# A change to a kernel

A Trainium2 kernel in raw Bass for eight cores. Each change is traced through the code before it is run; then its result is given, and at the end why.

## The inputs

From the reference program:

~~~python
kernel_name = 'mk_decoder_preln_d1_seqx_r2_6950f6'
~~~

The reference program's inputs, by name, type and shape, before any split over the cores:

~~~text
x: float32 [16, 100, 512]
ctx_1024: float32 [16, 722, 512]
L0_attn_qkv_w: float32 [1536, 512]
L0_attn_qkv_b: float32 [1536]
L0_attn_out_w: float32 [512, 512]
L0_attn_out_b: float32 [512]
L0_attn_decay_alpha: float32 [16]
L0_xattn_W_qkv: float32 [512, 1536]
L0_xattn_W_proj: float32 [512, 512]
L0_xattn_b_proj: float32 [512]
L0_ffn_router_w: float32 [16, 512]
L0_ffn_router_b: float32 [16]
L0_ffn_expert_w: float32 [16, 512, 512]
~~~

## The kernel

This version passes the check below. Parts that the changes do not touch are left out, as marked.

~~~python
from contextlib import ExitStack
import concourse.bass as bass
from concourse import mybir
F32 = mybir.dt.float32
F16 = mybir.dt.float16
ALU = mybir.AluOpType
ACT = mybir.ActivationFunctionType
AX = mybir.AxisListType
P = 128
NCORES = 8
B, T, D = 16, 100, 512
LB = B // NCORES
NTK = LB * T
S = 722
H, HD = 16, 32
E = 16
KD = D // P
HB = P // HD
NC = -(-S // P)
CS = [min(P, S - c * P) for c in range(NC)]
SH = S // 2
VW = 2 * HD + 1
NU = LB * KD
NSTEP = NU * NC
SROWS = 3 * HD
PADQ = P - T
WS = 64.0
SCALE = float(HD) ** -0.5
LN_EPS = 1e-5
EPS = 1e-10
BIG = 3.0e38
PR = 4
PV_LAG = PR - 1
NRAW = 4
ESLOTS = 7
BANKS = 8
WARM_UP = 20
IDLE_PRODUCTS = 3
PIECES = [("qkv", 0, KD), ("qkv", 1, KD), ("qkv", 2, KD), ("ctx0", 0, KD // 2), ("ctx0", 1, KD // 2), ("xqkv", 1, KD),
          ("xqkv", 2, KD), ("wo", 0, KD), ("xqkv", 0, KD), ("ctx1", 0, KD // 2), ("ctx1", 1, KD // 2), ("wp", 0, KD)]
PIECES += [("expert", e, KD) for e in range(E)]
CHUNKS = [(i, kd) for i, (_, _, n) in enumerate(PIECES) for kd in range(n)]
PIECE = {(name, k): i for i, (name, k, _) in enumerate(PIECES)}
def chunks_to(piece):
    return sum(n for _, _, n in PIECES[:piece + 1])
def chunks_of(piece):
    return range(chunks_to(piece) - PIECES[piece][2], chunks_to(piece))
NH = 7
STEPS = [(u, c) for u in range(NU) for c in range(NC)]
STD_AT, NORM_AT, TURN_AT, ROUTE_AT = (5, 2), (5, 3), (5, 4), (6, 0)
def after(step, n):
    return STEPS[STEPS.index(step) + n]
IDLE_AT = ((5, 1), (5, 2), (5, 3))
POINTS = [f"M{j}" for j in range(HB + 1)] + STEPS
DEALT = [
    ("M0", 2, [("K", 4, 0), ("K", 4, 1)]),
    ("M4", 1, [("K", 5, 0)]),
    ((0, 0), 2, [("K", 5, 1), ("V", 1, 0), ("K", 6, 0), ("K", 6, 1), ("K", 7, 0), ("K", 7, 1)]),
    ((2, 0), 3, [("V", 1, 1), ("V", 1, 2), ("V", 1, 3), ("V", 1, 4), ("V", 1, 5)]), ((4, 3), KD, [("X", 0)]),
    (TURN_AT, 1, [("T", 0)]), (ROUTE_AT, 1, [("R", 0)]), ((6, 1), 2, [("E", 0), ("E", 1), ("E", 2)]),
    ((7, 1), 1, [("G", 0), ("I", 0)]), ((7, 3), 2, [("E", 3)]),
]
FILL_AT = {}
for _point, _units in (
        ("F1", [("K", 0, 0), ("K", 0, 1)]), ("F2", [("K", 1, 0)]), ("F3", [("K", 1, 1)]), ("F4", [("V", 0, 0)]),
        ("F5", [("V", 0, 1)]), ("F6", [("V", 0, 2)]), ("F7", [("V", 0, 3)]), ("F8", [("V", 0, 4), ("K", 2, 0)]),
        ("F9", [("K", 2, 1)]), ("F10", [("K", 3, 0), ("K", 3, 1), ("V", 0, 5)])):
    FILL_AT[_point] = [(unit, 0, 1) for unit in _units]
for _first, _parts, _units in DEALT:
    _i = POINTS.index(_first)
    for _k, _unit in enumerate(_units):
        for _part in range(_parts):
            FILL_AT.setdefault(POINTS[_i + _k * _parts + _part], []).append((_unit, _part, _parts))
for _point, _units in (
        ("tail1", [("E", 4)]), ("tail2", [("X", 1)]), ("tail3", [("E", 5)]), ("tail4", [("T", 1), ("E", 6)]),
        ("tail5", [("R", 1)]), ("tail6", [("G", 1), ("I", 1)])):
    FILL_AT[_point] = [(unit, 0, 1) for unit in _units]
EVACUATE_AT = {}
for _point, _units in FILL_AT.items():
    for _unit, _part, _parts in _units:
        if _part == _parts - 1:
            _at = (POINTS + ["tail1"])[POINTS.index(_point) + 1] if _point in POINTS else _point
            EVACUATE_AT.setdefault(_at, []).append(_unit)
FILL = [unit for units in FILL_AT.values() for unit, part, _ in units if part == 0]
FILL_NO = {unit: i for i, unit in enumerate(FILL)}
TURNED = [u for u in FILL if u[0] in "KVT"]
LATER = [u for u in FILL if u[0] != "E"]
SPLIT_AT = {}
ON_POOL = {i for i, (piece, _) in enumerate(CHUNKS) if PIECES[piece][0].startswith("ctx")}
for _unit, _piece in enumerate([PIECE["wp", 0]] + [PIECE["expert", e] for e in range(NH)]):
    for _c, _chunk in zip((2, 3, 4, 5) if _unit == KD else (1, 3, 4, 5), chunks_of(_piece)):
        SPLIT_AT.setdefault((_unit, _c), []).append(_chunk)
HALF_BANKS = (2, 3, 4, 5, 6, 7, 2)
FULL = list(range(NH, E))
EBANKS = (0, 4, 6, 2)
def decoder_layer(nc, x_in, ctx_in, qkv_w, out_w, xqkv_w, xproj_w, router_w, expert_w, qk_bias, row_bias, decay,
                  ident_in, dist_in, ones_in, y_out):
    gate_dram = nc.dram_tensor("gate_scratch", [LB, E, T], F32, kind="Internal").ap()
    with ExitStack() as stack:
        base = -(-nc.sbuf_base // 64) * 64
        room = nc.sbuf_usable_end - base - 128
        stack.enter_context(nc.sbuf_tensor("slab", [P, room], mybir.dt.uint8))
        cursor = [base]
        def at(name, shape, dt):
            n = mybir.dt.size(dt)
            for s in shape[1:]:
                n *= s
            t = nc.alloc_sbuf_tensor_at(name, shape, dt, offset=cursor[0])
            cursor[0] += -(-n // 32) * 32
            assert cursor[0] <= base + room, (name, cursor[0] - base - room)
            return t
        def pair(name, shape):
            return at(name + "_hi", shape, F16), at(name + "_lo", shape, F16)
        def ring(name, n, shape, dt):
            return [at(f"{name}{i}", shape, dt) for i in range(n)]
        def sem(name):
            return stack.enter_context(nc.semaphore(name))
        ident = at("ident", [P, P], F32)
        rows = at("rows", [T, 3 * D + E], F32)
        vb_row, ob_row, pb_row = (rows[:, i * D:(i + 1) * D] for i in range(3))
        rb_row = rows[:, 3 * D:3 * D + E]
        decay_row = at("decay_row", [T, H], F32)
        qkb_col = at("qkb_col", [P, 2 * KD], F32)
        X = at("X", [T, LB, D], F32)
        xn = ring("xn", LB, [T, D], F32)
        x2e = xn
        nT_hi, nT_lo = pair("nT", [P, KD, NTK])
        attT_hi, attT_lo = pair("attT", [P, KD, NTK])
        qx_hi, qx_lo = pair("qx", [P, KD, NTK])
        router_raw = at("router_raw", [P, KD, E], F32)
        rT_hi, rT_lo = pair("rT", [P, KD, E])
        eps_col = at("eps_col", [P, 1], F32)
        stats, mv = at("stats", [T, LB, 6], F32), at("mv", [T, LB, 2], F32)
        log_var, rstd, shift = (at(n, [T, LB], F32) for n in ("log_var", "rstd", "shift"))
        softplus = at("softplus", [T, 3, H], F32)
        sm_max, sm_sum = ring("sm_max", LB, [T, H], F32), ring("sm_sum", LB, [T, H], F32)
        negm = at("negm", [T, LB * H], F32)
        att2 = ring("att2", 2, [T, HB, HD], F32)
        av_hi, av_lo = at("av_hi", [T, HB, HD], F32), at("av_lo", [T, HB, HD], F32)
        rden = at("rden", [T, HB], F32)
        lg, rep = (at(n, [T, LB, E + 2], F32) for n in ("lg", "rep"))
        top8 = at("top8", [T, LB, 8], F32)
        mask, ex, gate = (at(n, [T, LB, E], F32) for n in ("mask", "ex", "gate"))
        gsum = at("gsum", [T, LB, 8], F32)
        gateT = ring("gateT", LB, [E, T], F32)
        raw = ring("raw", NRAW, [P, KD * D], F32)
        wop_hi, wop_lo = pair("wop", [P, KD, D])
        ew = [None] * ESLOTS
        first = cursor[0]
        wqkv_hi, wqkv_lo = pair("wqkv", [P, 3, KD, D])
        end = cursor[0]
        cursor[0] = first
        ctx_hi, ctx_lo = [None] * LB, [None] * LB
        ctx_hi[1], ctx_lo[1] = pair("ctx1", [P, KD, S])
        gateB = at("gateB", [P, E, NTK], F32)
        assert cursor[0] <= end
        cursor[0] = first
        ew[5] = pair("ew5", [P, KD, D])
        plain = ring("plain", 2, [P, KD, T], F32)
        assert cursor[0] <= first + 2 * KD * S * 2
        cursor[0] = end
        wx, VA = [None] * 3, [None] * LB
        for i, old in enumerate(("wx0", "ctx0", "wx1", "VA0", "wx2")):
            first = cursor[0]
            ew[i] = pair(f"ew{i}", [P, KD, D])
            end = cursor[0]
            if old == "VA0":
                plain += [at(f"plain{k}", [P, KD, T], F32) for k in (2, 3)]
            cursor[0] = first
            if old == "ctx0":
                ctx_hi[0], ctx_lo[0] = pair("ctx0", [P, KD, S])
            elif old == "VA0":
                VA[0] = at("VA0", [P, NC, H, VW], F16)
            else:
                wx[int(old[2])] = pair(old, [P, KD, D])
            cursor[0] = max(cursor[0], end)
        first = cursor[0]
        k_hi, k_lo = pair("k", [P, 4, S])
        end = cursor[0]
        cursor[0] = first
        acc = at("acc", [P, KD, NTK], F32)
        tmp = ring("tmp", 2, [P, KD, NTK], F32)
        assert cursor[0] <= end
        cursor[0] = end
        first = cursor[0]
        VA[1] = at("VA1", [P, NC, H, VW], F16)
        keys_place = cursor[0]
        KS = ring("KS", 2, [SROWS + 1, HB, 2, S], F16)
        QS = at("QS", [SROWS + 1, HB, KD, NTK], F16)
        P32 = ring("P32", PR, [P, HB * T], F32)
        P_hi, P_lo = ring("P_hi", PR, [P, HB * T + PADQ], F16), ring("P_lo", PR, [P, HB * T + PADQ], F16)
        end = cursor[0]
        cursor[0] = keys_place
        ew[6] = pair("ew6", [P, KD, D])
        plain += [at(f"plain{k}", [P, KD, T], F32) for k in (4, 5)]
        assert cursor[0] <= keys_place + 2 * HB * S * 2
        cursor[0] = first
        kbd = at("kbd", [P, KD, LB, HB, T], F32)
        qT = at("qT", [P, KD, NTK], F32)
        probs = ring("probs", LB, [T, KD, HB * T], F32)
        pT = ring("pT", LB, [T, KD, HB * T], F32)
        decay_bias = at("decay_bias", [T, KD, HB * T], F32)
        V1 = ring("V1", LB, [T, D], F32)
        neg_dist = at("neg_dist", [T, T], F32)
        assert cursor[0] <= end
        cursor[0] = end
        psum = stack.enter_context(nc.psum_tensor("psum", [P, BANKS, 512], F32))
        x_ld, ident_ld, rows_ld, qkb_ld, dist_ld, router_ld = (
            sem(f"{n}_ld") for n in ("x", "ident", "rows", "qkb", "dist", "router"))
        decay_ld = sem("decay_ld")
        first_ld = sem("first_ld")
        raw_ld = [sem(f"raw_ld{i}") for i in range(NRAW)]
        split_hi, split_lo, split_lo_pool, router_split = (
            sem(n) for n in ("split_hi", "split_lo", "split_lo_pool", "router_split"))
        zeros_set, eps_set, kbd_set, pad_set = (sem(f"{n}_set") for n in ("zeros", "eps", "kbd", "pad"))
        sp_dve, sp_act, decay_set = sem("sp_dve"), sem("sp_act"), sem("decay_set")
        class Norm:
            def __init__(self, n):
                self.bn, self.var, self.log, self.rec, self.shift, self.xn, self.tr, self.hi, self.lo, self.bias = (
                    sem(f"ln{n}_{s}") for s in ("bn", "var", "log", "rec", "shift", "xn", "tr", "hi", "lo", "bias"))
        ln1, ln2, ln3 = Norm(1), Norm(2), Norm(3)
        ln1_xn1, k_ev, k_ev2 = sem("ln1_xn1"), sem("k_ev"), sem("k_ev2")
        qk_mm, qk_ev, v_mm, v_ev = sem("qk_mm"), sem("qk_ev"), sem("v_mm"), sem("v_ev")
        s1_mm, s1_t, s1_max, s1_exp, s1_rec, s1_nrm = (
            sem(f"s1_{n}") for n in ("mm", "t", "max", "exp", "rec", "nrm"))
        pT_tr, pT_ev, o1_mm, o1_hi, o1_lo = sem("pT_tr"), sem("pT_ev"), sem("o1_mm"), sem("o1_hi"), sem("o1_lo")
        out_mm, res1, q_mm, q_hi, q_lo = sem("out_mm"), sem("res1"), sem("q_mm"), sem("q_hi"), sem("q_lo")
        fill_mm, fill_hi, fill_free, plain_ev = sem("fill_mm"), sem("fill_hi"), sem("fill_free"), sem("plain_ev")
        ones_ld, qs_ld = sem("ones_ld"), sem("qs_ld")
        ks_ld = [sem(f"ks_ld{p}") for p in range(NU // 2)]
        max_mm, max_rd, max_tr, max_ev = sem("max_mm"), sem("max_rd"), sem("max_tr"), sem("max_ev")
        st_mm, p_exp, p_los, pv_mm = sem("st_mm"), sem("p_exp"), sem("p_los"), sem("pv_mm")
        nrm, att_rd, at_tr, at_hi, at_lo = sem("nrm"), sem("att_rd"), sem("at_tr"), sem("at_hi"), sem("at_lo")
        lg_set, top_dve, lg_exp, x2e_set = (sem(n) for n in ("lg_set", "top_dve", "lg_exp", "x2e_set"))
        gate_out, gate_ld = sem("gate_out"), [[sem(f"gate_ld{b}_{part}") for part in range(2)] for b in range(LB)]
        half_mm, half_mul, plain_mul = sem("half_mm"), sem("half_mul"), sem("plain_mul")
        e_mm, e_mul, e_add, y_st = sem("e_mm"), sem("e_mul"), sem("e_add"), sem("y_st")
        STACK_DMAS = 3
        TOP_STEPS = 16
        def need(eng, s, v):
            if v > 0:
                eng.wait_ge(s, v)
        def filled(eng, unit):
            if unit[0] == "E":
                eng.wait_ge(plain_ev, unit[1] + 1)
            else:
                eng.wait_ge(fill_free, LATER.index(unit) + 1)
        def is_split(eng, piece, kd=None):
            kd = PIECES[piece][2] - 1 if kd is None else kd
            chunks = range(chunks_to(piece - 1) + kd + 1)
            mine = [c for c in chunks if CHUNKS[c][0] == piece]
            if any(c in ON_POOL for c in mine):
                eng.wait_ge(split_lo_pool, sum(c in ON_POOL for c in chunks))
            if any(c not in ON_POOL for c in mine):
                eng.wait_ge(split_lo, sum(c not in ON_POOL for c in chunks))
        def expert_read(eng, e):
            if e < NH:
                eng.wait_ge(half_mm, e + 1)
            else:
                eng.wait_ge(e_mm, e - NH + 1)
        def add_no(e, b=None):
            return b * NH + e if e < NH else (LB - 1) * NH + e
        def normalisation(eng, st, b):
            if st is ln1 and b == 1:
                eng.wait_ge(ln1_xn1, 1)
            else:
                eng.wait_ge(st.xn, b + 1)
        def keys_stacked(eng):
            for p in (NU // 2 - 2, NU // 2 - 1):
                eng.wait_ge(ks_ld[p], 16 * STACK_DMAS)
        def raw_of(piece):
            n = PIECES[piece][2]
            w = S if n < KD else D
            return raw[piece % NRAW][:, 0:n * w].rearrange("p (k n) -> p k n", k=n)
        def split_of(piece):
            name, k, n = PIECES[piece]
            if name == "qkv":
                return wqkv_hi[:, k], wqkv_lo[:, k]
            if name == "xqkv":
                return wx[k][0][:], wx[k][1][:]
            if name == "expert":
                return ew[k % ESLOTS][0][:], ew[k % ESLOTS][1][:]
            if name in ("wo", "wp"):
                return wop_hi[:], wop_lo[:]
            b = int(name[-1])
            return ctx_hi[b][:, k * n:(k + 1) * n, :], ctx_lo[b][:, k * n:(k + 1) * n, :]
# ... lines 287 to 304 left out
        def first_of_engine(chunk):
            return not any((c in ON_POOL) == (chunk in ON_POOL) for c in chunks_of(CHUNKS[chunk][0]) if c < chunk)
        def weight_scale(piece):
            return 1.0 if PIECES[piece][0].startswith("ctx") else WS
        def split3(hi_a, lo_a, hi_b, lo_b):
            return ((hi_a, hi_b), (hi_a, lo_b), (lo_a, hi_b))
        def bank(i, n=P, cols=512):
            return psum[0:n, i, 0:cols]
        def blocks(i, n=P, k=KD, width=P):
            return psum[0:n, i, 0:k * width].rearrange("p (k w) -> p k w", w=width)
        def tokens(b):
            return slice(b * T, b * T + T)
        def fill_bank(unit):
            return FILL_NO[unit] % 2
        def score_bank(m, f2):
            return (4, 6, 2, 4)[m] + f2
        def turn_bank(m, f2):
            return (6, 2, 4, 6)[m] + f2
        ATTEND_BANK, OUT_BANK, LN2_BANK, Q_BANKS, WARM_UP_BANK = 2, 4, 6, (2, 3, 4, 5), 7
        def max_bank(h):
            return (2, 4, 6, 2)[h] if h < HB else 2
# ... lines 326 to 328 left out
            def load(piece):
                if piece >= NRAW:
                    is_split(sp, piece - NRAW)
                name, k, n = PIECES[piece]
                src = {"qkv": qkv_w, "xqkv": xqkv_w, "expert": expert_w, "wo": out_w, "wp": xproj_w,
                       "ctx0": ctx_in[0], "ctx1": ctx_in[1]}[name]
                src = src[k] if name in ("qkv", "xqkv", "expert") else src
                if name.startswith("ctx"):
                    src = src[:, k * n:(k + 1) * n, :]
                sp.dma_start(raw_of(piece), src).then_inc(raw_ld[piece % NRAW], 16)
# ... lines 339 to 352 left out
            def stack_queries():
                for r, part in enumerate((qx_hi, qx_lo, qx_hi)):
                    sp.dma_start(QS[HD * r:HD * r + HD, :, :, :], part[:]).then_inc(qs_ld, 16)
            def stack_keys(p):
                filled(sp, ("K", 2 * p + 1, 1))
                if p >= 2:
                    sp.wait_ge(st_mm, (2 * p - 2) * NC)
                two = slice(2 * p % 4, 2 * p % 4 + 2)
                for r, part in enumerate((k_hi, k_hi, k_lo)):
                    sp.dma_start(KS[p % 2][HD * r:HD * r + HD, :, :, :], part[:, two, :]).then_inc(ks_ld[p], 16)
# ... lines 363 to 372 left out
            def load_next():
                if nxt[0] < len(PIECES):
                    load(nxt[0])
                    nxt[0] += 1
            def send_gates(b):
                filled(sp, ("G", b))
                sp.dma_start(gate_dram[b], gateT[b][:]).then_inc(gate_out, 16)
                sp.wait_ge(gate_out, 16 * (b + 1))
                for part in range(2):
                    es = slice(part * NH, NH if part == 0 else E)
                    sp.dma_start(gateB[:, es, tokens(b)],
                                 gate_dram[b][es, :].partition_broadcast(P)).then_inc(gate_ld[b][part], 16)
# ... lines 385 to 409 left out
            def add_bias(st, b, bias):
                normalisation(pool, st, b)
                pool.tensor_tensor(X[:, b, :], X[:, b, :], bias, ALU.add).then_inc(st.bias, 1)
            def scale_probs(m):
                b, hf = m // 2, m % 2
                pool.wait_ge(s1_rec, m + 1)
                heads = slice(hf * H // 2, (hf + 1) * H // 2)
                pr = probs[b][:].rearrange("q f (j k) -> q (f j) k", j=HB)[:, heads, :]
                pool.tensor_tensor(pr, pr, sm_sum[b][:, heads].unsqueeze(2).to_broadcast([T, H // 2, T]),
                                   ALU.mult).then_inc(s1_nrm, 1)
            def split(chunk):
                piece, kd = CHUNKS[chunk]
                if chunk not in ON_POOL:
                    return
                if first_of_engine(chunk):
                    split_place_free(pool, piece)
                pool.wait_ge(split_hi, chunk + 1)
                hi, lo = split_of(piece)
                pool.tensor_tensor(lo[:, kd, :], raw_of(piece)[:, kd, :], hi[:, kd, :],
                                   ALU.subtract).then_inc(split_lo_pool, 1)
# ... lines 430 to 449 left out
            def add_parts(u):
                pool.wait_ge(nrm, 3 * u + 3)
                need(pool, at_tr, u - 1)
                pool.tensor_tensor(att2[u % 2][:], av_hi[:], av_lo[:], ALU.add).then_inc(att_rd, 1)
# ... lines 454 to 465 left out
            def add_expert(i, cols):
                need(pool, e_add, i)
                a = acc[:, :, cols]
                t = tmp[i % 2][:, :, 0:cols.stop - cols.start]
                pool.tensor_tensor(a, a, t, ALU.add).then_inc(e_add, 1)
# ... lines 471 to 489 left out
            def split(chunk):
                piece, kd = CHUNKS[chunk]
                if chunk == 0:
                    act.wait_ge(first_ld, 16)
                elif kd == 0 or chunk == KD // 2:
                    act.wait_ge(raw_ld[piece % NRAW], 16 * (piece // NRAW + 1))
                if kd == 0:
                    split_place_free(act, piece)
                last = act.activation(split_of(piece)[0][:, kd, :], raw_of(piece)[:, kd, :], ACT.Copy,
                                      scale=weight_scale(piece))
                last.then_inc(split_hi, 1)
            def split_piece(name, k=0):
                for chunk in chunks_of(PIECE[name, k]):
                    split(chunk)
            def inverse_std(st, b):
                act.wait_ge(st.var, b + 1)
                act.activation(log_var[:, b:b + 1], mv[:, b, 1:2], ACT.Ln, bias=eps_col[0:T, 0:1]).then_inc(st.log, 1)
                act.wait_ge(st.log, b + 1)
                act.activation(rstd[:, b:b + 1], log_var[:, b:b + 1], ACT.Exp, scale=-0.5).then_inc(st.rec, 1)
            def normalised(st, b):
                act.wait_ge(st.shift, b + 1)
                act.activation(xn[b][:], X[:, b, :], ACT.Identity, bias=shift[:, b:b + 1],
                               scale=rstd[:, b:b + 1]).then_inc(st.xn, 1)
            def turned_hi(st, b, bk):
                act.wait_ge(st.tr, b + 1)
                act.activation(nT_hi[:, :, tokens(b)], blocks(bk, width=T), ACT.Copy).then_inc(st.hi, 1)
# ... lines 516 to 531 left out
            def qk_out(i):
                act.wait_ge(qk_mm, i + 1)
                src = psum[:, 4 + i % 4, 0:NTK]
                if i < KD:
                    act.activation(qT[:, i, :], src, ACT.Identity, bias=qkb_col[:, i:i + 1],
                                   scale=1.0 / WS).then_inc(qk_ev, 1)
                    return
                for j in range(HB // 2):
                    r = slice(HD * j, HD * j + HD)
                    last = act.activation(kbd[r, i - KD, :, j, :], src[r, :].rearrange("p (b t) -> p b t", b=LB),
                                          ACT.Identity, bias=qkb_col[r, i:i + 1], scale=1.0 / WS)
                last.then_inc(k_ev, 1)
# ... lines 544 to 556 left out
            def exponentials(m):
                b, hf = m // 2, m % 2
                act.wait_ge(s1_max, m + 1)
                for h in range(hf * H // 2, (hf + 1) * H // 2):
                    pr = probs[b][:, h // HB, (h % HB) * T:(h % HB + 1) * T]
                    last = act.activation(pr, pr, ACT.Exp, bias=sm_max[b][:, h:h + 1], accum_out=sm_sum[b][:, h:h + 1])
                last.then_inc(s1_exp, 1)
            def turned_probs(m):
                b, hf = m // 2, m % 2
                for f2 in range(2):
                    act.wait_ge(pT_tr, 2 * m + f2 + 1)
                    act.activation(pT[b][:, 2 * hf + f2, :], bank(turn_bank(m, f2), T, HB * T),
                                   ACT.Copy).then_inc(pT_ev, 1)
            def attended_hi(b):
                act.wait_ge(o1_mm, b + 1)
                act.activation(attT_hi[:, :, tokens(b)], blocks(ATTEND_BANK + b, width=T), ACT.Copy).then_inc(o1_hi, 1)
# ... lines 573 to 633 left out
            def max_out(u):
                b, f = u // KD, u % KD
                act.wait_ge(max_tr, u + 1)
                act.activation(QS[SROWS:SROWS + 1, :, f, tokens(b)],
                               psum[SROWS:SROWS + 1, 2, 0:HB * T].rearrange("o (j t) -> o j t", j=HB),
                               ACT.Copy).then_inc(max_ev, 1)
            def attended_again_hi(u):
                b, f = u // KD, u % KD
                act.wait_ge(at_tr, u + 1)
                act.activation(attT_hi[:, f, tokens(b)], psum[:, 6 + u % 2, 300:300 + T], ACT.Copy).then_inc(at_hi, 1)
            def gate_exp(b):
                act.wait_ge(top_dve, b * TOP_STEPS + 2)
                act.activation(ex[:, b, :], ex[:, b, :], ACT.Exp).then_inc(lg_exp, 1)
# ... lines 647 to 680 left out
            def split(chunk):
                piece, kd = CHUNKS[chunk]
                if chunk in ON_POOL:
                    return
                if first_of_engine(chunk):
                    split_place_free(dve, piece)
                dve.wait_ge(split_hi, chunk + 1)
                hi, lo = split_of(piece)
                dve.scalar_tensor_tensor(out=lo[:, kd, :], in0=raw_of(piece)[:, kd, :], scalar=weight_scale(piece),
                                         in1=hi[:, kd, :], op0=ALU.mult, op1=ALU.subtract).then_inc(split_lo, 1)
            def split_piece(name, k=0):
                for chunk in chunks_of(PIECE[name, k]):
                    split(chunk)
            def statistics(st, b):
                dve.bn_stats(stats[:, b, :], X[:, b, :]).then_inc(st.bn, 1)
                dve.wait_ge(st.bn, b + 1)
                dve.bn_aggr(mv[:, b, :], stats[:, b, :]).then_inc(st.var, 1)
            def scale_shift(st, b):
                dve.wait_ge(st.rec, b + 1)
                dve.scalar_tensor_tensor(out=shift[:, b:b + 1], in0=mv[:, b, 0:1], scalar=-1.0, in1=rstd[:, b:b + 1],
                                         op0=ALU.mult, op1=ALU.mult).then_inc(st.shift, 1)
            def turned_lo(st, b, bk):
                dve.wait_ge(st.hi, b + 1)
                dve.scalar_tensor_tensor(out=nT_lo[:, :, tokens(b)], in0=blocks(bk, width=T), scalar=1.0,
                                         in1=nT_hi[:, :, tokens(b)], op0=ALU.mult, op1=ALU.subtract).then_inc(st.lo, 1)
# ... lines 706 to 731 left out
            def keys_out(i):
                dve.wait_ge(qk_mm, i + 1)
                for j in range(HB // 2, HB):
                    r = slice(HD * j, HD * j + HD)
                    last = dve.tensor_scalar(kbd[r, i - KD, :, j, :],
                                             psum[r, 4 + i % 4, 0:NTK].rearrange("p (b t) -> p b t", b=LB), 1.0 / WS,
                                             qkb_col[r, i:i + 1], ALU.mult, ALU.add)
                last.then_inc(k_ev2, 1)
            def v_out(b):
                dve.wait_ge(v_mm, b + 1)
                dve.scalar_tensor_tensor(out=V1[b][:], in0=bank(b, T), scalar=1.0 / WS, in1=vb_row, op0=ALU.mult,
                                         op1=ALU.add).then_inc(v_ev, 1)
            dve.wait_ge(rows_ld, 16)
            def half(hf):
                return slice(hf * H // 2, (hf + 1) * H // 2)
            def by_head(b):
                return probs[b][:].rearrange("q f (j k) -> q (f j) k", j=HB)
            def logits(m):
                b, hf = m // 2, m % 2
                dve.wait_ge(s1_mm, m + 1)
                f, bk = slice(2 * hf, 2 * hf + 2), score_bank(m, 0)
                dve.scalar_tensor_tensor(out=probs[b][:, f, :], in0=psum[0:T, bk:bk + 2, 0:HB * T], scalar=SCALE,
                                         in1=decay_bias[:, f, :], op0=ALU.mult, op1=ALU.add).then_inc(s1_t, 1)
                dve.wait_ge(s1_t, m + 1)
                dve.tensor_reduce(sm_max[b][:, half(hf)], by_head(b)[:, half(hf), :], AX.X, ALU.max,
                                  negate=True).then_inc(s1_max, 1)
            def invert_sums(m):
                b, hf = m // 2, m % 2
                dve.wait_ge(s1_exp, m + 1)
                dve.reciprocal(sm_sum[b][:, half(hf)], sm_sum[b][:, half(hf)]).then_inc(s1_rec, 1)
            def attended_lo(b):
                dve.wait_ge(o1_hi, b + 1)
                dve.scalar_tensor_tensor(out=attT_lo[:, :, tokens(b)], in0=blocks(ATTEND_BANK + b, width=T), scalar=1.0,
                                         in1=attT_hi[:, :, tokens(b)], op0=ALU.mult, op1=ALU.subtract).then_inc(o1_lo, 1)
            def residual(b, src, bias, done):
                dve.wait_ge(bias, b + 1)
                dve.scalar_tensor_tensor(out=X[:, b, :], in0=src, scalar=1.0 / WS, in1=X[:, b, :], op0=ALU.mult,
                                         op1=ALU.add).then_inc(done, 1)
                dve.wait_ge(done, b + 1)
# ... lines 771 to 877 left out
            def maximum(h):
                dve.wait_ge(max_mm, h + 1)
                bk = max_bank(h)
                dve.tensor_reduce(negm[:, h:h + 1], psum[0:T, bk:bk + 2, 0:SH], AX.XY, ALU.max,
                                  negate=True).then_inc(max_rd, 1)
            def normalise(u):
                pv = psum[0:T, 6 + u % 2, 0:HB * VW].rearrange("q (j w) -> q j w", w=VW)
                dve.wait_ge(pv_mm, (u + 1) * NC)
                need(dve, att_rd, u)
                dve.reciprocal(rden[:].unsqueeze(2), pv[:, :, HD:HD + 1]).then_inc(nrm, 1)
                dve.wait_ge(nrm, 3 * u + 1)
                scale = rden[:].unsqueeze(2).to_broadcast([T, HB, HD])
                dve.tensor_tensor(av_hi[:], pv[:, :, 0:HD], scale, ALU.mult).then_inc(nrm, 1)
                dve.tensor_tensor(av_lo[:], pv[:, :, HD + 1:VW], scale, ALU.mult).then_inc(nrm, 1)
            def attended_again_lo(u):
                b, f = u // KD, u % KD
                dve.wait_ge(at_hi, u + 1)
                dve.scalar_tensor_tensor(out=attT_lo[:, f, tokens(b)], in0=psum[:, 6 + u % 2, 300:300 + T], scalar=1.0,
                                         in1=attT_hi[:, f, tokens(b)], op0=ALU.mult, op1=ALU.subtract).then_inc(at_lo, 1)
            chained = [0]
            def chain(ins):
                chained[0] += 1
                ins.then_inc(top_dve, 1)
                dve.wait_ge(top_dve, chained[0])
            def share(b, i):
                return gsum[:, b, i:i + 1].to_broadcast([T, E])
            def largest_logits(b):
                lg_b = lg[:, b, 0:E]
                filled(dve, ("R", b))
                chain(dve.max(top8[:, b, :], lg[:, b, :]))
                chain(dve.tensor_tensor(ex[:, b, :], lg_b, top8[:, b, 2:3].to_broadcast([T, E]), ALU.subtract))
                chain(dve.match_replace(rep[:, b, :], top8[:, b, :], lg[:, b, :], -BIG))
                chain(dve.tensor_tensor(mask[:, b, :], rep[:, b, 0:E], lg_b, ALU.not_equal))
            def router_softmax(b):
                ex_b = ex[:, b, :]
                dve.wait_ge(lg_exp, b + 1)
                chain(dve.tensor_reduce(gsum[:, b, 0:1], ex_b, AX.X, ALU.add))
                chain(dve.reciprocal(gsum[:, b, 1:2], gsum[:, b, 0:1]))
                chain(dve.tensor_tensor(ex_b, ex_b, share(b, 1), ALU.mult))
                chain(dve.tensor_tensor(ex_b, ex_b, mask[:, b, :], ALU.mult))
                chain(dve.tensor_reduce(gsum[:, b, 2:3], ex_b, AX.X, ALU.add))
            def gates(b):
                ex_b = ex[:, b, :]
                chain(dve.tensor_scalar(gsum[:, b, 2:3], gsum[:, b, 2:3], EPS, None, ALU.add))
                chain(dve.reciprocal(gsum[:, b, 3:4], gsum[:, b, 2:3]))
                chain(dve.tensor_tensor(ex_b, ex_b, share(b, 3), ALU.mult))
                chain(dve.tensor_reduce(gsum[:, b, 4:5], ex_b, AX.X, ALU.add))
                chain(dve.tensor_scalar(gsum[:, b, 5:6], gsum[:, b, 4:5], EPS, WS, ALU.max, ALU.mult))
                chain(dve.reciprocal(gsum[:, b, 6:7], gsum[:, b, 5:6]))
                chain(dve.tensor_tensor(gate[:, b, :], ex_b, share(b, 6), ALU.mult))
            def residual_with_router(b):
                dve.tensor_scalar(gsum[:, b, 5:6], gsum[:, b, 4:5], EPS, None, ALU.mult).then_inc(x2e_set, 1)
                dve.wait_ge(x2e_set, 2 * b + 1)
                dve.tensor_scalar(x2e[b][:], X[:, b, :], gsum[:, b, 5:6], None, ALU.add).then_inc(x2e_set, 1)
# ... lines 932 to 997 left out
            def product(dst, stationary, moving, arrive=None, part=0, parts=1):
                n = 0
                for kd in range(KD):
                    if arrive is not None and n * parts // (3 * KD) == part:
                        arrive(kd)
                    for a, b in split3(*stationary(kd), *moving(kd)):
                        if n * parts // (3 * KD) == part:
                            mm = pe.matmul(dst, a, b, start=(n == 0), stop=(n == 3 * KD - 1), skip_group_check=parts > 1)
                        n += 1
                return mm
            def transposes(dst, src):
                for kd in range(KD):
                    last = pe.transpose(dst[:, kd, 0:T], src[0:T, kd * P:kd * P + P], ident[0:T, 0:T])
                return last
            def turn_tokens(st, b, bk):
                normalisation(pe, st, b)
                transposes(blocks(bk, width=T), xn[b]).then_inc(st.tr, 1)
            def arriving(name, k=0):
                return lambda kd: is_split(pe, PIECE[name, k], kd)
            def keep_warm(bk, operand, n):
                for _ in range(n):
                    pe.matmul(bank(bk, P, 2 * NTK), operand[:, 0, 0:P], operand[:, 0:2, :], start=True, stop=True)
# ... lines 1020 to 1031 left out
            def values(b):
                product(bank(b, T), lambda kd: (nT_hi[:, kd, tokens(b)], nT_lo[:, kd, tokens(b)]),
                        lambda kd: (wqkv_hi[:, 2, kd, :], wqkv_lo[:, 2, kd, :]),
                        arriving("qkv", 2) if b == 0 else None).then_inc(v_mm, 1)
            def scores(m):
                b, hf = m // 2, m % 2
                for f2 in range(2):
                    f = 2 * hf + f2
                    mm = pe.matmul(bank(score_bank(m, f2), T, HB * T), qT[:, f, tokens(b)],
                                   kbd[:, f, b, :, :].rearrange("p j t -> p (j t)"), start=True, stop=True)
                mm.then_inc(s1_mm, 1)
            def turn_probs(m):
                b, hf = m // 2, m % 2
                pe.wait_ge(s1_nrm, m + 1)
                pe.wait_ge(s1_t, min(m + 2, 4))
                need(pe, pT_ev, 2 if m == 3 else 0)
                for f2 in range(2):
                    for j in range(HB):
                        tr = pe.transpose(psum[0:T, turn_bank(m, f2), j * T:j * T + T],
                                          probs[b][:, 2 * hf + f2, j * T:j * T + T], ident[0:T, 0:T])
                    tr.then_inc(pT_tr, 1)
            def attend(b):
                pe.wait_ge(pT_ev, 4 * b + 4)
                pe.wait_ge(v_ev, b + 1)
                for f in range(KD):
                    for j in range(HB):
                        h = f * HB + j
                        mm = pe.matmul(psum[HD * j:HD * j + HD, ATTEND_BANK + b, f * T:f * T + T],
                                       V1[b][:, h * HD:h * HD + HD], pT[b][:, f, j * T:j * T + T], start=True, stop=True)
                mm.then_inc(o1_mm, 1)
            def project_out(b):
                pe.wait_ge(o1_lo, b + 1)
                pe.wait_ge(pT_ev, 6)
                product(bank(OUT_BANK + b, T), lambda kd: (attT_hi[:, kd, tokens(b)], attT_lo[:, kd, tokens(b)]),
                        lambda kd: (wop_hi[:, kd, :], wop_lo[:, kd, :]),
                        arriving("wo") if b == 0 else None).then_inc(out_mm, 1)
            def expert(e, dst, cols, half_done=None, part=0, parts=1):
                hi, lo = ew[e % ESLOTS]
                mm = None
                for nb in range(KD):
                    if nb * parts // KD != part:
                        continue
                    n = slice(nb * P, nb * P + P)
                    mm = product(dst(nb), lambda kd: (hi[:, kd, n], lo[:, kd, n]),
                                 lambda kd: (nT_hi[:, kd, cols], nT_lo[:, kd, cols]))
                    if half_done is not None and nb == KD // 2 - 1:
                        mm.then_inc(half_done, 1)
                return mm
# ... lines 1080 to 1168 left out
            def scores_for_max(h):
                u = h // HB
                b, f, j = u // KD, u % KD, h % HB
                if j == 0:
                    pe.wait_ge(ks_ld[u // 2], 16 * STACK_DMAS)
                need(pe, max_rd, h if h >= HB else h - HB + 2)
                need(pe, max_ev, u)
                for i in range(2):
                    mm = pe.matmul(bank(max_bank(h) + i, T, SH), QS[0:SROWS, j, f, tokens(b)],
                                   KS[u // 2 % 2][0:SROWS, j, u % 2, SH * i:SH * i + SH], start=True, stop=True)
                mm.then_inc(max_mm, 1)
            def turn_max(u):
                pe.wait_ge(max_rd, (u + 1) * HB)
                for j in range(HB):
                    mm = pe.matmul(psum[SROWS:SROWS + 1, 2, j * T:j * T + T], negm[:, u * HB + j:u * HB + j + 1],
                                   ident[0:T, 0:T], start=True, stop=True)
                mm.then_inc(max_tr, 1)
# ... lines 1186 to 1203 left out
            def turn_attended(u):
                pe.wait_ge(att_rd, u + 1)
                pe.transpose(psum[:, 6 + u % 2, 300:300 + T], att2[u % 2][:].rearrange("q j d -> q (j d)"),
                             ident[0:T, 0:T]).then_inc(at_tr, 1)
# ... lines 1208 to 1264 left out
def kernel(x, ctx_1024, L0_attn_qkv_w, L0_attn_qkv_b, L0_attn_out_w, L0_attn_out_b, L0_attn_decay_alpha,
# ... lines 1266 to 1269 left out
    def whole(a):
        return np.ascontiguousarray(np.asarray(a))
    def by_rows(w, parts=1):
        w = np.asarray(w).reshape(KD, P, parts, -1).transpose(2, 1, 0, 3)
        return whole(w if parts > 1 else w[0])
    def repeated(a, n):
        return np.broadcast_to(np.asarray(a), (n,) + np.asarray(a).shape)
    def heads_inside(w):
        return np.asarray(w).reshape(D, KD, HB, HD).transpose(0, 1, 3, 2).reshape(D, D)
# ... lines 1279 to 1300 left out
    a = {n: nc.dram_tensor(n, v.shape, mybir.dt.from_np(v.dtype), kind="ExternalInput").ap() for n, v in maps[0].items()}
    y = nc.dram_tensor("y", (P, KD, NTK), F32, kind="ExternalOutput").ap()
# ... lines 1303 to 1308 left out
~~~

## The check

Each version is built for the chip and then run in the instruction-level simulator with its race detector on. The run must end, and the outputs must be finite and agree with the reference within bounds. A version can fail by a data race, a semaphore race, a deadlock, NaN or inf, wrong values, a read of memory that it has not written, or a refusal by the build. The simulator fills memory that was never written with NaN and refuses most reads of bytes that still belong to an earlier tile.

## Change 1, to the kernel above

~~~diff
--- before.py
+++ after.py
@@ -55,8 +55,9 @@
 DEALT = [
     ("M0", 2, [("K", 4, 0), ("K", 4, 1)]),
     ("M4", 1, [("K", 5, 0)]),
-    ((0, 0), 2, [("K", 5, 1), ("V", 1, 0), ("K", 6, 0), ("K", 6, 1), ("K", 7, 0), ("K", 7, 1)]),
-    ((2, 0), 3, [("V", 1, 1), ("V", 1, 2), ("V", 1, 3), ("V", 1, 4), ("V", 1, 5)]), ((4, 3), KD, [("X", 0)]),
+    ((0, 0), 2, [("K", 5, 1)]), ((0, 2), 3, [("V", 1, 0)]), ((0, 5), 2, [("K", 6, 0)]), ((1, 1), 3, [("K", 6, 1)]),
+    ((1, 4), KD, [("V", 1, 1)]), ((2, 2), 3, [("K", 7, 0), ("K", 7, 1), ("V", 1, 2), ("V", 1, 3)]),
+    ((4, 2), 2, [("V", 1, 4), ("V", 1, 5)]), ((5, 0), 1, [("X", 0)]),
     (TURN_AT, 1, [("T", 0)]), (ROUTE_AT, 1, [("R", 0)]), ((6, 1), 2, [("E", 0), ("E", 1), ("E", 2)]),
     ((7, 1), 1, [("G", 0), ("I", 0)]), ((7, 3), 2, [("E", 3)]),
 ]
~~~

### Trace

1. One hunk, in DEALT. It re-times cross-attention fill units K(6,0) to K(7,1), V(1,0) to V(1,5) and X(0). Derived tables that move: FILL_AT, EVACUATE_AT, FILL, FILL_NO (banks 0/1), TURNED and LATER (thresholds of `fill_free`). No shape, allocation or semaphore is added.

2. Placement by hand: NC = 6 and POINTS is M0..M4, then (0,0)..(7,5). K51 at (0,0)-(0,1); V10 (0,2)-(0,4); K60 (0,5)-(1,0); K61 (1,1)-(1,3); V11 (1,4)-(2,1); K70 (2,2)-(2,4); K71 (2,5)-(3,1); V12 (3,2)-(3,4); V13 (3,5)-(4,1); V14 (4,2)-(4,3); V15 (4,4)-(4,5); X0 (5,0). The starts and ends tile without gap or overlap, and no unit is lost: twelve before, twelve after.

3. Are split products complete? `n * parts // (3 * KD) == part` has 12 products. With 3 parts n = 0-3, 4-7, 8-11; with 4 parts three each; with 2 parts six each; with 1 all. Each n falls in one part, so one start and one stop remain.

4. Do two units open at once share a bank? `fill_bank` is `FILL_NO[unit] % 2`, and FILL follows first parts in dictionary order. The new order is K51, V10, K60, K61, V11, K70, K71, V12..V15, X0, so neighbours alternate. K71 reuses V11's bank: V11 evacuates at (2,2), K71 starts at (2,5). X0 reuses V14's: evacuated (4,4), X0 at (5,0). X0 keeps its number, hence every later unit its bank. The fill body is partly left out, but its tables agree.

5. Do counted waits still name the right unit? `LATER.index(unit) + 1` follows FILL, and evacuation points rise in that order: (0,2), (0,5), (1,1), (1,4), (2,2), (2,5), (3,2), (3,5), (4,2), (4,4), (5,0), (5,1). The counts move together.

6. Can `stack_keys(3)` starve? It waits for K71, evacuated at (3,2), and `st_mm` of 4*6 = 24, which needs all score steps of u = 0..3, through (3,5). K71 is earlier. `stack_keys(2)` needs K51, whose place is unchanged. K6 and K7 reach slots 2 and 3 later than before, so pair 1's stacking has more time.

7. Are V blocks ready? With PV_LAG = 3, values for (4,0)..(4,5) fall at (4,3), (4,4), (4,5), (5,0), (5,1), (5,2). V10 to V15 evacuate at (0,5), (2,2), (3,5), (4,2), (4,4), (5,0): each before its use. A wait for all six at the first block would stop the TensorEngine before V15 is computed; weighted_values is partly left out, so that is not claimed.

8. Does X0 see its inputs? It was last touched at (5,0) and evacuated at (5,1); both hold still. Its latest operand is u = 3, whose values end at (4,2). STD_AT stays (5,2), after (5,1).

9. Weight places: `ew[2]` lies on wx1, which K units read. SPLIT_AT puts expert 2's first chunk at (3,1), the point of K71's last products; K71 evacuates at (3,2). If split_place_free waits for the products, the TensorEngine reaches them without the split. If it waits for `filled`, ScalarE could stand before its own evacuation. Its body is left out and is not guessed at. `ew[4]` on wx2 is first split at (5,1), after V15's evacuation at (5,0). `ew[5]`, over ctx1, comes at (6,1), later still.

10. Other overlays: gateB and plain0/1 lie on ctx1. E0 starts at (6,1), the gates after (7,1), both past V15. Nothing moved is read late there.

11. Weighing: the printed tables, banks, counts and deadlines stay consistent. The riskiest new access is expert 2's split over wx1 beside K71 at (3,1); a hang there is the leading alternative, but it depends on an unseen wait. The closest printed closing lines are `FILL_AT.setdefault(...)`, which ends K71's products at (3,1), and the ordered `LATER.index` counts. A narrow pass is forecast, with deadlock next.

Verdict before the run: it passes the check (chance of passing: 54 in 100).

### Result

The version passed the check. It also gave the right result on a Trainium2 chip.

## Why change 1 passed

A near version failed with a data race:

~~~text
RaceCondition: Single-core race (core 0)
READ(X_53) without proper synchronization with prior op WRITE(X_53) which is DVE instruction #172, but this READ is only synchronized with DVE instructions through #171.
Prior Instruction I-1500 : DVE TensorScalarPtr wait:S[ln2_bias]>=1 out=[dt.float32@X_53_set:[[1024, 100], [1, 512]]] in=[dt.float32@psum_set+512:[[4096, 100], [1, 512]], 0.015625, dt.float32@X_53_set:[[1024, 100], [1, 512]]] op0=AluOpType.mult reverse0=False op1=AluOpType.add reverse1=False apply_transpose=False is_tensor_scalar_addr=False is_scalar_tensor_tensor=True is_tensor_tensor_scan=False negate_second_output=False  update:S[fill_free]++1
[cut]
~~~

From that version to this one:

~~~diff
--- before.py
+++ after.py
@@ -57,6 +57,6 @@
     ("M4", 1, [("K", 5, 0)]),
     ((0, 0), 2, [("K", 5, 1)]), ((0, 2), 3, [("V", 1, 0)]), ((0, 5), 2, [("K", 6, 0)]), ((1, 1), 3, [("K", 6, 1)]),
-    ((1, 4), KD, [("V", 1, 1)]), ((2, 2), 3, [("K", 7, 0), ("K", 7, 1), ("V", 1, 2), ("V", 1, 3), ("V", 1, 4)]),
-    ((4, 5), 2, [("V", 1, 5)]), ((4, 3), KD, [("X", 0)]),
+    ((1, 4), KD, [("V", 1, 1)]), ((2, 2), 3, [("K", 7, 0), ("K", 7, 1), ("V", 1, 2), ("V", 1, 3)]),
+    ((4, 2), 2, [("V", 1, 4), ("V", 1, 5)]), ((5, 0), 1, [("X", 0)]),
     (TURN_AT, 1, [("T", 0)]), (ROUTE_AT, 1, [("R", 0)]), ((6, 1), 2, [("E", 0), ("E", 1), ("E", 2)]),
     ((7, 1), 1, [("G", 0), ("I", 0)]), ((7, 3), 2, [("E", 3)]),
~~~

The easiest thing to break is the meaning of a `fill_free` count. `filled` waits for `LATER.index(unit) + 1`, so a unit's evacuation must come in the same order as its first part in FILL. Here no two moved units are open at once, and evacuations rise in FILL order: V14 at (4,4), V15 at (5,0), X0 at (5,1).

The near version breaks this. V14 is dealt (4,2)-(4,4), V15 (4,5)-(5,0), and `((4, 3), KD, [("X", 0)])` covers (4,3)-(5,0). X0's first part precedes V15's, so LATER lists X0 first. Both end at (5,0), where V15 stands first in the list, so EVACUATE_AT at (5,1) holds V15, then X0. V15's evacuation therefore meets the count that X0's readers wait for.

The message agrees: the X write is DVE #172 and carries `S[fill_free]++1`, while the read is ordered only through #171, likely V15's evacuation. The source `psum_set+512` is bank 1, as X0's number 27 gives there; in the passing version X0 is 28, bank 0. The message does not print the reader; likely it is the LN3 statistics, since the write waits for `ln2_bias`, which `add_bias` raises only after LN2's normalisation. The rule comes from the code's counted wait, and the message confirms it.

The trace in hindsight. The forecast was right. Step 5 decided it: it checked that `LATER.index(unit) + 1` and the evacuation points rise together, which is exactly what the near version breaks. Steps 2 and 4 supply its placements and the unit order, and their numbers recount.

One statement is false, without effect on the verdict: step 10 puts gateB on ctx1. The code allocates `gateB` after `pair("ctx1", ...)` without setting the cursor back, so it lies behind ctx1 on the old wqkv place; only ew5 and plain0/1 lie on ctx1.

Step 9 rested on split_place_free, which is left out; step 7 left the form of the wait in weighted_values open; step 4 noted that fill is partly unseen. The result settles the step 9 doubt: expert 2's split at (3,1) beside K71 does not hang. It also shows that the first values block does not stop the TensorEngine. The last step ranked expert 2's split as riskiest, although the ordered counts, named second, are what the near run shows to matter.

To carry over. When fill units are re-dealt under one counted semaphore, list first-part order and evacuation order side by side: if two units overlap and finish out of start order, a wait computed from start order releases a reader too early.
